# A change to a kernel

A Trainium2 kernel in Tile. Each change is traced through the code before it is run; then its result is given, and at the end why.

## The inputs

From the reference program:

~~~python
kernel_name = 'mk_sandwich_d1_jaxref_r4_72d827'
_drawn_inputs = setup_inputs
def setup_inputs(seed: int=0):
    np.random.seed(seed)
    _w = jnp.asarray
    def _L0_attn_setup():
        import jax, jax.numpy as jnp
        import numpy as np
        D_MODEL = 256
        NUM_HEADS = 16
        D_H = D_MODEL // NUM_HEADS
        BATCH, SEQ = (4, 512)
        key = jax.random.key(seed)
        kx, kq, kk, kv, ko = jax.random.split(key, 5)
        sigma = (2.0 / (D_MODEL + D_MODEL)) ** 0.5
        def trunc(k):
            return jax.random.truncated_normal(k, -3.0, 3.0, (D_MODEL, D_MODEL), dtype=jnp.float32) * sigma
        return {'x': jax.random.normal(kx, (BATCH, SEQ, D_MODEL), dtype=jnp.float32), 'Wq': trunc(kq), 'Wk': trunc(kk), 'Wv': trunc(kv), 'Wo': trunc(ko)}
    _L0_attn_in = _L0_attn_setup()
    def _L0_ffn_setup():
        import jax, jax.numpy as jnp
        import numpy as np
        ALPHA = 1.702
        LIMIT = 7.0
        TOP_K = 2
        key = jax.random.key(seed)
        ks = jax.random.split(key, 4)
        B, S, H, E, I = (2, 256, 256, 8, 512)
        return {'hidden_states': jax.random.normal(ks[0], (B, S, H), jnp.float32), 'router_weight': jax.random.normal(ks[1], (E, H), jnp.float32), 'router_bias': jnp.zeros((E,), jnp.float32), 'gate_up_proj': jax.random.normal(ks[2], (E, H, 2 * I), jnp.float32) * 0.02, 'gate_up_bias': jnp.zeros((E, 2 * I), jnp.float32), 'down_proj': jax.random.normal(ks[3], (E, I, H), jnp.float32) * 0.02, 'down_bias': jnp.zeros((E, H), jnp.float32)}
    _L0_ffn_in = _L0_ffn_setup()
    _d = {'L0_attn_x': _L0_attn_in['x'], 'L0_attn_Wq': _L0_attn_in['Wq'], 'L0_attn_Wk': _L0_attn_in['Wk'], 'L0_attn_Wv': _L0_attn_in['Wv'], 'L0_attn_Wo': _L0_attn_in['Wo'], 'L0_ffn_router_weight': _L0_ffn_in['router_weight'], 'L0_ffn_router_bias': _L0_ffn_in['router_bias'], 'L0_ffn_gate_up_proj': _L0_ffn_in['gate_up_proj'], 'L0_ffn_gate_up_bias': _L0_ffn_in['gate_up_bias'], 'L0_ffn_down_proj': _L0_ffn_in['down_proj'], 'L0_ffn_down_bias': _L0_ffn_in['down_bias']}
    _x0 = _d['L0_attn_x']
    _d['L0_attn_x'] = jax.random.normal(jax.random.fold_in(jax.random.key(seed), 1), (8, 1024, 256), dtype=_x0.dtype)
    del _x0
    return _d
def setup_inputs(seed=0):
    import zlib
    import numpy as np
    out = dict(_drawn_inputs(seed))
    spreads = {'L0_ffn_router_bias': (0.0, 0.486),
     'L0_ffn_gate_up_bias': (0.0, 0.1),
     'L0_ffn_down_bias': (0.0, 0.1)}
    factors = {}
    for name, (base, spread) in spreads.items():
        noise = np.random.default_rng([zlib.crc32(name.encode()), seed]).standard_normal(out[name].shape)
        drawn = base * np.exp(spread * noise) if base else spread * noise
        out[name] = jnp.asarray(drawn.astype(out[name].dtype))
    for name, factor in factors.items():
        out[name] = (out[name] * factor).astype(out[name].dtype)
    return out
~~~

## The kernel

This version passes the check below. Parts that the changes do not touch are left out, as marked.

~~~python
import itertools
from collections import deque
from contextlib import ExitStack
import concourse.bass as bass
import concourse.tile as tile
from concourse import mybir
from concourse.bass import ds, ts
from concourse.masks import make_identity
from concourse._compat import with_exitstack
F32 = mybir.dt.float32
AF = mybir.ActivationFunctionType
ALU = mybir.AluOpType
AX = mybir.AxisListType
PSUM = bass.MemoryType.PSUM
P = 128
EPS = 1e-5
NEG = -3.0e38
ALPHA = 1.702
LIMIT = 7.0
def lockstep(*gens):
    live = list(gens)
    while live:
        for g in list(live):
            if next(g, "end") == "end":
                live.remove(g)
# ... lines 26 to 41 left out
):
    nc = tc.nc
    B, S, D = x.shape
    H = 16
    DH = D // H
    HS = 32
    HG = P // HS
    NG = H // HG
    VS = DH + 1
    KT = D // P
    NB = S // P
    QC = 512
    NC = S // QC
    E = router_w.shape[0]
    FF = down.shape[1]
    FT = FF // P
    TB = 512
    NT = B * S // TB
    NTB = TB // P
    I32 = mybir.dt.int32
    TOPK = 2
    TS = 256
    TN = TS // P
    R = B * S + TS
    ROWS = E * R + TS
    NTILES = (B * S * TOPK - E) // TS + E
    const = ctx.enter_context(tc.tile_pool(name="const", bufs=1))
    small = ctx.enter_context(tc.tile_pool(name="small", bufs=4))
    dram = ctx.enter_context(tc.tile_pool(name="dram", bufs=1, space=bass.MemoryType.DRAM))
    x1_dram = [
        dram.tile([P, NTB, D], F32, tag=f"x1d{t}", name=f"x1d{t}") for t in range(NT)
    ]
    xs_dram = dram.tile([ROWS, D], F32, name="xsd")
    ys_dram = dram.tile([NTILES * TS, D], F32, name="ysd")
    bias_dram = dram.tile([E, P, 2 * FT + D], F32, name="biasd")
    x_t = x.rearrange("b (t n p) d -> (b t) p n d", p=P, n=NTB)
    out_t = out.rearrange("b (t n p) d -> (b t) p n d", p=P, n=NTB)
    ident = const.tile([P, P], F32, name="ident")
    make_identity(nc, ident)
    nhalf = const.tile([P, NTB], F32, name="nhalf")
    nc.gpsimd.memset(nhalf, -0.5)
    cmask = const.tile([P, QC], F32, name="cmask")
# ... lines 84 to 88 left out
    lower = const.tile([P, NTB, E, E], F32, name="lower")
# ... lines 90 to 94 left out
    upper = const.tile([P, NTB, E, E], F32, name="upper")
# ... lines 96 to 100 left out
    before = const.tile([P, P], F32, name="before")
# ... lines 102 to 106 left out
    ones = const.tile([P, P], F32, name="ones")
    nc.gpsimd.memset(ones, 1.0)
    region = const.tile([P, NTB, E], F32, name="region")
# ... lines 110 to 113 left out
    zeros = const.tile([P, TN, D], F32, name="zeros")
    nc.gpsimd.memset(zeros, 0.0)
    wT = {
        name: const.tile([P, KT, D], F32, name=f"w{name}T") for name in ("q", "k", "v", "o")
    }
    rwT = const.tile([P, KT, E], F32, name="rwT")
    rbias = const.tile([P, NTB, E], F32, name="rbias")
    slots = const.tile([P, NT, TOPK, NTB], I32, name="slots")
    is_r = const.tile([P, NT, TOPK, NTB, E], F32, name="is_r")
    chosen_w = const.tile([P, NT, TOPK, NTB], F32, name="chosen_w")
    count = const.tile([P, E], F32, name="count")
    nc.gpsimd.memset(count, 0.0)
    attn = ExitStack()
    xp = attn.enter_context(tc.tile_pool(name="xload", bufs=2))
    def load_x(b):
        xt = xp.tile([P, NB, D], F32, tag="x", name=f"x_{b}")
        for t in range(NB // NTB):
            nc.sync.dma_start(out=xt[:, ts(t, NTB), :], in_=x_t[b * (NB // NTB) + t])
        return xt
    xs = {0: load_x(0)}
    with tc.tile_pool(name="wprep", bufs=2) as wp, tc.tile_pool(
        name="wprep_ps", bufs=2, space=PSUM
    ) as wps:
        for name, w in (("q", wq), ("k", wk), ("v", wv), ("o", wo)):
            wr = wp.tile([P, KT, D], F32, tag="wr")
            nc.sync.dma_start(out=wr, in_=w.rearrange("(t p) i -> p t i", p=P))
            for kt in range(KT):
                ps = wps.tile([P, KT, P], F32, tag="wps")
# ... lines 142 to 148 left out
        rwr = wp.tile([E, D], F32, tag="rwr")
        nc.sync.dma_start(out=rwr, in_=router_w)
        ps = wps.tile([P, KT, E], F32, tag="wps")
        for kt in range(KT):
            nc.tensor.transpose(ps[:, kt, :], rwr[:, ts(kt, P)], ident[:E, :E])
        nc.vector.tensor_copy(rwT, ps)
        gubr = wp.tile([E * 2 * FT, P], F32, tag="gubr")
        nc.sync.dma_start(out=gubr, in_=gate_up_b.rearrange("e (c p) -> (e c) p", p=P))
        ps = wps.tile([P, E * 2 * FT], F32, tag="wps")
        nc.tensor.transpose(ps, gubr, ident[: E * 2 * FT, : E * 2 * FT])
        bias = wp.tile([P, E, 2 * FT + D], F32, tag="bias")
# ... lines 160 to 170 left out
    def ln_stats(src, nb):
        st = small.tile([P, NTB, 6], F32, tag="st", name="st")
        mv = small.tile([P, NTB, 2], F32, tag="mv", name="mv")
        for n in range(nb):
            nc.vector.bn_stats(st[:, n, :], src[:, n, :])
            nc.vector.bn_aggr(mv[:, n, :], st[:, n, :])
        ve = small.tile([P, NTB], F32, tag="ve", name="ve")
        nc.vector.tensor_scalar(
            ve[:, :nb], mv[:, :nb, 1:2].rearrange("p n c -> p (n c)"), EPS, None, ALU.add
        )
        rstd = small.tile([P, NTB], F32, tag="rstd", name="rstd")
        nc.gpsimd.tensor_tensor(rstd[:, :nb], ve[:, :nb], nhalf[:, :nb], ALU.pow)
        return mv, rstd
    def ln_apply(dst, src, mv, rstd, n):
        nc.vector.tensor_scalar(
            dst, src, mv[:, n, 0:1], rstd[:, n : n + 1], ALU.subtract, ALU.mult
        )
    with attn:
        ap1 = attn.enter_context(tc.tile_pool(name="attn1", bufs=1))
        ap2 = attn.enter_context(tc.tile_pool(name="attn2", bufs=2))
        ptp = attn.enter_context(tc.tile_pool(name="pt", bufs=3))
        ps_a = attn.enter_context(tc.tile_pool(name="ps_a", bufs=3, space=PSUM))
        ps_b = attn.enter_context(tc.tile_pool(name="ps_b", bufs=3, space=PSUM))
        ps_v = attn.enter_context(tc.tile_pool(name="ps_v", bufs=1, space=PSUM))
        ps_m = attn.enter_context(tc.tile_pool(name="ps_m", bufs=1, space=PSUM))
        NU = 3
        vps, qPs, kPs = [], [], []
        uns, xnTs = {}, {}
        for i in range(2):
            vp = ap1.tile([P, NB, H * VS + HS - VS], F32, name=f"vpad{i}")
            nc.gpsimd.memset(vp, 1.0)
            vps.append(vp)
        for i in range(NU):
            qPs.append(ap1.tile([P, S], F32, name=f"qP{i}"))
            kp = ap1.tile([P, S], F32, name=f"kP{i}")
            nc.gpsimd.memset(kp, 1.0)
            kPs.append(kp)
        def prep(b):
            xt = xs[b]
            xnT = ap1.tile([P, KT, S], F32, tag="xnT", name=f"xnT_{b}")
            xnTs[b] = xnT
            for t in range(NB // NTB):
                mv, rstd = ln_stats(xt[:, ts(t, NTB), :], NTB)
                yield
                xn = ap2.tile([P, NTB, D], F32, tag="xn", name=f"xn_{b}_{t}")
                for n in range(NTB):
                    ln_apply(xn[:, n, :], xt[:, t * NTB + n, :], mv, rstd, n)
                yield
                for kt in range(KT):
                    ps = ps_m.tile([P, NTB, P], F32, tag="m", name=f"xps_{b}_{t}_{kt}")
                    for n in range(NTB):
                        nc.tensor.transpose(ps[:, n, :], xn[:, n, ts(kt, P)], ident)
                    nc.scalar.copy(xnT[:, kt, ts(t, TB)], ps.rearrange("p n c -> p (n c)"))
                    yield
            for n2 in range(NB // 2):
                ps = ps_m.tile([P, 2, D], F32, tag="m", name=f"vps_{b}_{n2}")
                for k in range(2):
                    for kt in range(KT):
                        nc.tensor.matmul(
                            ps[:, k, :], lhsT=xnT[:, kt, ts(2 * n2 + k, P)], rhs=wT["v"][:, kt, :],
                            start=(kt == 0), stop=(kt == KT - 1),
                        )
                nc.scalar.copy(
                    vps[b % 2][:, ts(n2, 2), : H * VS].rearrange(
                        "p n (h c) -> p n h c", c=VS
                    )[:, :, :, :DH],
                    ps.rearrange("p n (h d) -> p n h d", d=DH),
                )
                yield
        def project(b):
            for g2 in range(NG // 2):
                for name in ("q", "k"):
                    un = ap1.tile([P, S], F32, tag=f"un{name}{g2}", name=f"un{name}_{b}_{g2}")
                    uns[b, g2, name] = un
                    for c in range(NC):
                        ps = ps_m.tile([P, QC], F32, tag="m", name=f"pj{name}_{b}_{g2}_{c}")
                        for kt in range(KT):
                            nc.tensor.matmul(
                                ps, lhsT=wT[name][:, kt, ts(g2, P)], rhs=xnTs[b][:, kt, ts(c, QC)],
                                start=(kt == 0), stop=(kt == KT - 1),
                            )
                        nc.scalar.copy(un[:, ts(c, QC)], ps)
                        yield
        def spread(u):
            b, g = divmod(u, NG)
            for name, dsts in (("q", qPs), ("k", kPs)):
                for hh in range(HG):
                    nc.sync.dma_start(
                        out=dsts[u % NU][ds(hh * HS, DH), :],
                        in_=uns[b, g // 2, name][ds((g % 2 * HG + hh) * DH, DH), :],
                    )
        A_TILES, B_TILES = [], []
# ... lines 263 to 267 left out
        def maxima_tiles(u):
            b, g = divmod(u, NG)
            qP, kP = qPs[u % NU], kPs[u % NU]
            mx = ap2.tile([P, HG, NB, NC], F32, tag="mx", name=f"mx_{u}")
            nc.gpsimd.memset(mx, NEG)
            def rows(c):
                n = QC // P
                nm = ap2.tile([P, HG, n], F32, tag="nm", name=f"nm_{u}_{c}")
                nc.vector.tensor_reduce(nm, mx[:, :, ts(c, n), :], AX.X, ALU.max, negate=True)
                yield
                ps = ps_m.tile([HG * n, P], F32, tag="m", name=f"nmps_{u}_{c}")
                nc.tensor.transpose(ps, nm.rearrange("p h i -> p (h i)"), ident)
                nmT = ap2.tile([HG * n, P], F32, tag="nmT", name=f"nmT_{u}_{c}")
                nc.vector.tensor_copy(nmT, ps)
                for hh in range(HG):
                    nc.sync.dma_start(
                        out=qP[hh * HS + DH : hh * HS + DH + 1, ts(c, QC)].rearrange(
                            "o (i q) -> o i q", q=P
                        ),
                        in_=nmT[ts(hh, n), :],
                    )
                yield
            left = {c: sum(i * P // QC == c for i, _, _ in A_TILES) for c in range(NC)}
            def head(k, hh):
                i, c, w = A_TILES[k]
                r = ds(hh * HS, DH)
                ps = ps_a.tile([P, QC], F32, tag="a", name=f"sa_{u}_{k}_{hh}")
                def scores():
                    nc.tensor.matmul(
                        ps[:, :w], lhsT=qP[r, ts(i, P)], rhs=kP[r, ds(c * QC, w)],
                        start=True, stop=True,
                    )
                def reduce():
                    m = mx[:, hh, i, c : c + 1]
                    if c == i * P // QC:
                        nc.vector.tensor_tensor_reduce(
                            out=ps[:, :w], in0=ps[:, :w], in1=cmask[:, QC - w :],
                            scale=1.0, scalar=NEG, op0=ALU.add, op1=ALU.max, accum_out=m,
                        )
                    else:
                        nc.vector.tensor_reduce(m, ps[:, :w], AX.X, ALU.max)
                return scores, reduce
            def done(k):
                c = A_TILES[k][0] * P // QC
                left[c] -= 1
                if not left[c]:
                    back.appendleft(rows(c))
            return head, done
        def values_tiles(u):
            b, g = divmod(u, NG)
            qP, kP, vp = qPs[u % NU], kPs[u % NU], vps[b % 2]
            state = {}
            def head(k, hh):
                c, j, off = B_TILES[k]
                if k not in state:
                    state[k] = ptp.tile([P, HG, QC], F32, tag="pT", name=f"pT_{u}_{k}")
                pT = state[k]
                r = ds(hh * HS, VS)
                ps = ps_b.tile([P, QC], F32, tag="b", name=f"sb_{u}_{k}_{hh}")
                def scores():
                    nc.tensor.matmul(
                        ps[:, off:], lhsT=kP[r, ts(j, P)], rhs=qP[r, ds(c * QC + off, QC - off)],
                        start=True, stop=True,
                    )
                def exps():
                    nc.scalar.activation(pT[:, hh, off:], ps[:, off:], AF.Exp)
                return scores, exps
            def masked(k):
                c, j, off = B_TILES[k]
                if j * P >= c * QC:
                    d = state[k][:, :, off : off + P]
                    nc.gpsimd.affine_select(
                        out=d, in_=d, compare_op=ALU.is_ge, fill=0.0,
                        base=0, pattern=[[0, HG], [1, P]], channel_multiplier=-1,
                    )
            def weighted(k):
                c, j, off = B_TILES[k]
                last = j == (c + 1) * QC // P - 1
                if j == 0:
                    state["av"] = ps_v.tile([P, QC], F32, tag="v", name=f"av_{u}_{c}")
                av, pT = state["av"], state.pop(k)
                for hh in range(HG):
                    nc.tensor.matmul(
                        av[ds(hh * HS, HS), off:],
                        lhsT=vp[:, j, ds((g * HG + hh) * VS, HS)],
                        rhs=pT[:, hh, off:],
                        start=(j == 0), stop=last,
                    )
                if last:
                    avs = ap2.tile([P, QC], F32, tag="avs", name=f"avs_{u}_{c}")
                    nc.scalar.copy(avs, av)
                    back.appendleft(normalize(u, c, avs))
            return head, masked, weighted
        a_toks = {}
        def normalize(u, c, avs):
            b, g = divmod(u, NG)
            n = QC // P
            if (b, c) not in a_toks:
                a_toks[b, c] = ap2.tile([P, n, H, DH], F32, tag=f"atok{c}", name=f"atok_{b}_{c}")
            a = a_toks[b, c]
            ps = ps_m.tile([P, n, P], F32, tag="m", name=f"avt_{u}_{c}")
            for i in range(n):
                nc.tensor.transpose(ps[:, i, :], avs[:, ts(i, P)], ident)
            ph = ps.rearrange("p i (h r) -> p i h r", r=HS)
            rec = ap2.tile([P, n, HG], F32, tag="rec", name=f"rec_{u}_{c}")
            nc.vector.reciprocal(rec, ph[:, :, :, DH : DH + 1].rearrange("p i h o -> p i (h o)"))
            nc.vector.tensor_tensor(
                a[:, :, ts(g, HG), :], ph[:, :, :, :DH],
                rec.unsqueeze(3).to_broadcast([P, n, HG, DH]), ALU.mult,
            )
            if g == NG - 1:
                back.appendleft(finish(b, c))
            yield
        def finish(b, c):
            a = a_toks.pop((b, c)).rearrange("p n h d -> p n (h d)")
            aT = ap2.tile([P, KT, QC], F32, tag="aT", name=f"aT_{b}_{c}")
            for kt in range(KT):
                ps = ps_m.tile([P, NTB, P], F32, tag="m", name=f"aps_{b}_{c}_{kt}")
                for n in range(NTB):
                    nc.tensor.transpose(ps[:, n, :], a[:, n, ts(kt, P)], ident)
                nc.scalar.copy(aT[:, kt, :], ps.rearrange("p n q -> p (n q)"))
                yield
            y = ap2.tile([P, NTB, D], F32, tag="y", name=f"y_{b}_{c}")
            for n2 in range(NTB // 2):
                ps = ps_m.tile([P, 2, D], F32, tag="m", name=f"yps_{b}_{c}_{n2}")
                for k in range(2):
                    for kt in range(KT):
                        nc.tensor.matmul(
                            ps[:, k, :], lhsT=aT[:, kt, ts(n2 * 2 + k, P)], rhs=wT["o"][:, kt, :],
                            start=(kt == 0), stop=(kt == KT - 1),
                        )
                nc.scalar.copy(y[:, ts(n2, 2), :], ps)
                yield
            mv, rstd = ln_stats(y, NTB)
            yield
            for n in range(NTB):
                ln_apply(y[:, n, :], y[:, n, :], mv, rstd, n)
            nc.gpsimd.tensor_tensor(y, y, xs[b][:, ts(c, NTB), :], ALU.add)
            nc.sync.dma_start(out=x1_dram[b * NC + c], in_=y)
            back.appendleft(route(b * NC + c, y))
            yield
        def route(t, x1):
            mv, rstd = ln_stats(x1, NTB)
            yield
            xn = ap2.tile([P, NTB, D], F32, tag="xn2", name=f"xn2_{t}")
            for n in range(NTB):
                ln_apply(xn[:, n, :], x1[:, n, :], mv, rstd, n)
            yield
            xT = ap1.tile([P, KT, TB], F32, tag="xT", name=f"xT_{t}")
            for kt in range(KT):
                ps = ps_m.tile([P, NTB, P], F32, tag="m", name=f"x2ps_{t}_{kt}")
                for n in range(NTB):
                    nc.tensor.transpose(ps[:, n, :], xn[:, n, ts(kt, P)], ident)
                nc.scalar.copy(xT[:, kt, :], ps.rearrange("p n c -> p (n c)"))
                yield
            lps = ps_m.tile([P, NTB, E], F32, tag="m", name=f"lps_{t}")
            for n in range(NTB):
                for kt in range(KT):
                    nc.tensor.matmul(
                        lps[:, n, :], lhsT=xT[:, kt, ts(n, P)], rhs=rwT[:, kt, :],
                        start=(kt == 0), stop=(kt == KT - 1),
                    )
            lg = ap2.tile([P, NTB, E], F32, tag="lg", name=f"lg_{t}")
            nc.vector.tensor_tensor(lg, lps, rbias, ALU.add)
            mx = small.tile([P, NTB], F32, tag="lmx", name="lmx")
            nc.vector.tensor_reduce(mx, lg, AX.X, ALU.max)
# ... lines 434 to 436 left out
            sc = ap2.tile([P, NTB, E], F32, tag="sc", name=f"sc_{t}")
# ... lines 438 to 440 left out
            yield
            sm = small.tile([P, NTB], F32, tag="lsm", name="lsm")
            nc.vector.tensor_reduce(sm, sc, AX.X, ALU.add)
            nc.vector.reciprocal(sm, sm)
            nc.vector.tensor_tensor(
                sc, sc, sm.unsqueeze(2).to_broadcast([P, NTB, E]), ALU.mult
            )
            rank = ap2.tile([P, NTB, E], F32, tag="rank", name=f"rank_{t}")
            s_j = sc.unsqueeze(2).to_broadcast([P, NTB, E, E])
            s_e = sc.unsqueeze(3).to_broadcast([P, NTB, E, E])
            gt = ap1.tile([P, NTB, E, E], F32, tag="gt", name=f"gt_{t}")
            ge = ap1.tile([P, NTB, E, E], F32, tag="ge", name=f"ge_{t}")
            nc.vector.tensor_tensor(gt, s_j, s_e, ALU.is_gt)
            nc.vector.tensor_tensor(ge, s_j, s_e, ALU.is_ge)
            nc.vector.tensor_tensor(gt, gt, upper, ALU.mult)
            nc.vector.tensor_tensor(ge, ge, lower, ALU.mult)
            nc.vector.tensor_tensor(ge, ge, gt, ALU.add)
            nc.vector.tensor_reduce(rank, ge, AX.X, ALU.add)
            yield
            chosen = ap2.tile([P, NTB, E], F32, tag="chosen", name=f"chosen_{t}")
            for r in range(TOPK):
                nc.vector.tensor_scalar(is_r[:, t, r], rank, float(r), None, ALU.is_equal)
            nc.vector.tensor_scalar(chosen, rank, float(TOPK), None, ALU.is_lt)
            cps = ps_m.tile([P, 2, NTB, E], F32, tag="m", name=f"cps_{t}")
            for k, m in enumerate((before, ones)):
                nc.tensor.matmul(
                    cps[:, k].rearrange("p n e -> p (n e)"), lhsT=m,
                    rhs=chosen.rearrange("p n e -> p (n e)"), start=True, stop=True,
                )
            slot = ap2.tile([P, NTB, E], F32, tag="slot", name=f"slot_{t}")
            nc.vector.tensor_tensor(slot, cps[:, 0], region, ALU.add)
            for n in range(NTB):
                nc.vector.tensor_tensor(slot[:, n, :], slot[:, n, :], count, ALU.add)
                nc.vector.tensor_tensor(count, count, cps[:, 1, n, :], ALU.add)
            yield
            for of, dst in ((slot, slots), (sc, chosen_w)):
                pick = ap2.tile([P, TOPK, NTB, E], F32, tag="pick", name=f"pick_{t}")
# ... lines 478 to 480 left out
                if dst is slots:
                    sf = ap2.tile([P, TOPK, NTB], F32, tag="sf", name=f"sf_{t}")
                    nc.vector.tensor_reduce(sf, pick, AX.X, ALU.add)
                    nc.vector.tensor_copy(slots[:, t], sf)
                else:
                    nc.vector.tensor_reduce(chosen_w[:, t], pick, AX.X, ALU.add)
            for n in range(NTB):
                for r in range(TOPK):
                    nc.gpsimd.indirect_dma_start(
                        out=xs_dram[:, :],
                        out_offset=bass.IndirectOffsetOnAxis(ap=slots[:, t, r, n : n + 1], axis=0),
                        in_=xn[:, n, :], in_offset=None,
                    )
                    yield
        back = deque()
        def pump(n):
            while n and back:
                job = back[0]
                if next(job, "end") == "end":
                    back.remove(job)
                else:
                    n -= 1
        K = len(A_TILES)
        DELAY = 2
        for _ in itertools.chain(prep(0), project(0)):
            pass
        spread(0)
        second, late = None, deque()
        for u in range(B * NG + 1):
            first = None
            if u < B * NG:
                b, g = divmod(u, NG)
                if b + 1 < B:
                    if g == 2:
                        while back:
                            pump(1)
                        xs[b + 1] = load_x(b + 1)
                        back.append(prep(b + 1))
                    if g == 3:
                        while back:
                            pump(1)
                        back.append(project(b + 1))
                if g < NG - 1:
                    spread(u + 1)
                first = maxima_tiles(u)
            for k in range(K):
                for pair in range(2):
                    heads = []
                    for i in range(2):
                        if first:
                            heads.append(first[0](k, 2 * pair + i))
                        if second:
                            heads.append(second[0](k, 2 * (1 - pair) + i))
                    for scores, _ in reversed(heads):
                        scores()
                    for _, use in heads:
                        use()
                    if not pair and (len(late) > DELAY - 1 or (late and not second)):
                        f, kk = late.popleft()
                        f(kk)
                if first:
                    first[1](k)
                if second:
                    second[1](k)
                    late.append((second[2], k))
                pump(2 if back and len(back) > 2 else 1)
            if u < B * NG and g == NG - 1 and b + 1 < B:
                while back:
                    pump(1)
                spread(u + 1)
            second = values_tiles(u) if first else None
        while late:
            f, kk = late.popleft()
            f(kk)
        while back:
            pump(1)
    m1 = ctx.enter_context(tc.tile_pool(name="moe1", bufs=1))
    m2 = ctx.enter_context(tc.tile_pool(name="moe2", bufs=2))
    m3 = ctx.enter_context(tc.tile_pool(name="moe3", bufs=3))
    ps_gu = ctx.enter_context(tc.tile_pool(name="ps_gu", bufs=4, space=PSUM))
    ps_dn = ctx.enter_context(tc.tile_pool(name="ps_dn", bufs=2, space=PSUM))
    ps_x = ctx.enter_context(tc.tile_pool(name="ps_x", bufs=2, space=PSUM))
    cnt = m1.tile([P, E], I32, name="cnt")
    nc.vector.tensor_scalar(cnt, count, float(TS - 1), None, ALU.add)
    nc.vector.tensor_scalar(cnt, cnt, TS.bit_length() - 1, None, ALU.logical_shift_right)
    ntile = m1.tile([P, E], F32, name="ntile")
    nc.vector.tensor_copy(ntile, cnt)
    ends = m1.tile([P, E], F32, name="ends")
# ... lines 569 to 573 left out
    step = m1.tile([P, E], F32, name="step")
    nc.vector.tensor_scalar(step, ntile, float(-TS), float(R), ALU.mult, ALU.add)
    itile = m1.tile([P, NTILES, E], F32, name="itile")
# ... lines 577 to 580 left out
    past = m1.tile([P, NTILES, E], F32, name="past")
# ... lines 582 to 584 left out
    tab = m1.tile([P, 2, NTILES], F32, name="tab")
# ... lines 586 to 595 left out
    itab = m1.tile([P, 2, NTILES], I32, name="itab")
    nc.vector.tensor_copy(itab, tab)
    shift = m1.tile([P, E], F32, name="shift")
# ... lines 599 to 602 left out
    moved = m1.tile([P, nr, E], F32, name="moved")
# ... lines 604 to 607 left out
    places = m1.tile([P, nr], F32, name="places")
# ... lines 609 to 612 left out
    yslots = m1.tile([P, NT, TOPK, NTB], I32, name="yslots")
    nc.vector.tensor_copy(yslots.rearrange("p t r n -> p (t r n)"), places)
    tail = m1.tile([P, E], F32, name="tail")
    nc.vector.tensor_tensor(tail, count, region[:, 0, :], ALU.add)
    itail = m1.tile([P, E], I32, name="itail")
    nc.vector.tensor_copy(itail, tail)
    def loaded(ap, most):
        return nc.values_load(
            ap, engines=[mybir.EngineType.SP], min_val=0, max_val=most,
            skip_runtime_bounds_check_because="tables made on the chip from counts of tokens",
        )
    def rows(dram_tile, at):
        return dram_tile[ds(at, TS), :].rearrange("(n p) d -> p n d", p=P)
    nc.sync.dma_start(out=rows(xs_dram, E * R), in_=zeros)
    for e in range(E):
        at = loaded(itail[0:1, e : e + 1], E * R)
        nc.sync.dma_start(out=rows(xs_dram, at), in_=zeros)
    def load_tile(i):
        e = loaded(itab[0:1, 0, i : i + 1], E - 1)
        at = loaded(itab[0:1, 1, i : i + 1], E * R)
        xs_sb = m3.tile([P, TN, D], F32, tag="xs", name=f"xs_{i}")
        nc.sync.dma_start(out=xs_sb, in_=rows(xs_dram, at))
        wg = m3.tile([P, KT, 2 * FF], F32, tag="wg", name=f"wg_{i}")
# ... lines 636 to 638 left out
        bs = m3.tile([P, 2 * FT + D], F32, tag="bs", name=f"bs_{i}")
# ... lines 640 to 642 left out
        wd = m3.tile([P, FT, D], F32, tag="wd", name=f"wd_{i}")
# ... lines 644 to 647 left out
    def turned(i, xs_sb):
        ps = ps_x.tile([P, KT, TS], F32, tag="x", name=f"xtps_{i}")
        for kt in range(KT):
            for n in range(TN):
                nc.tensor.transpose(ps[:, kt, ts(n, P)], xs_sb[:, n, ts(kt, P)], ident)
        xT = m2.tile([P, KT, TS], F32, tag="xsT", name=f"xsT_{i}")
        nc.scalar.copy(xT, ps)
        return xT
    def hidden(i, xT, wg, bs, act):
        for f in range(FT):
            ps = ps_gu.tile([P, 2, TS], F32, tag="gu", name=f"gu_{i}_{f}")
# ... lines 659 to 666 left out
            gt = m3.tile([P, TS], F32, tag="gate", name=f"gate_{i}_{f}")
# ... lines 668 to 670 left out
            sg = m3.tile([P, TS], F32, tag="sig", name=f"sig_{i}_{f}")
            nc.scalar.activation(sg, gt, AF.Sigmoid, scale=ALPHA)
            up = m3.tile([P, TS], F32, tag="up", name=f"up_{i}_{f}")
# ... lines 674 to 681 left out
    def lower_half(i, act, wd, bs):
        ps = ps_dn.tile([P, TN, D], F32, tag="dn", name=f"dn_{i}")
# ... lines 684 to 690 left out
        y = m2.tile([P, TN, D], F32, tag="ys", name=f"ys_{i}")
# ... lines 692 to 696 left out
    AHEAD = 2
# ... lines 698 to 700 left out
    for i in range(NTILES):
        if i + AHEAD < NTILES:
            loads[i + AHEAD] = load_tile(i + AHEAD)
        _, wg, bs, wd = loads.pop(i)
        act = m2.tile([P, FT, TS], F32, tag="act", name=f"act_{i}")
# ... lines 706 to 713 left out
    def load_both(t):
        x1 = m3.tile([P, NTB, D], F32, tag="x1", name=f"x1_{t}")
        nc.sync.dma_start(out=x1, in_=x1_dram[t])
        yy = m3.tile([P, TOPK, NTB, D], F32, tag="yy", name=f"yy_{t}")
        for n in range(NTB):
            for r in range(TOPK):
                nc.gpsimd.indirect_dma_start(
                    out=yy[:, r, n, :], out_offset=None, in_=ys_dram[:, :],
                    in_offset=bass.IndirectOffsetOnAxis(ap=yslots[:, t, r, n : n + 1], axis=0),
                )
        return x1, yy
    both = {t: load_both(t) for t in range(2)}
    for t in range(NT):
        if t + 2 < NT:
            both[t + 2] = load_both(t + 2)
        x1, yy = both.pop(t)
        acc = m2.tile([P, NTB, D], F32, tag="acc", name=f"acc_{t}")
# ... lines 731 to 738 left out
        mv, rstd = ln_stats(acc, NTB)
        for n in range(NTB):
            ln_apply(acc[:, n, :], acc[:, n, :], mv, rstd, n)
        o = m2.tile([P, NTB, D], F32, tag="o", name=f"o_{t}")
        nc.gpsimd.tensor_tensor(o, acc, x1, ALU.add)
        nc.sync.dma_start(out=out_t[t], in_=o)
_INS = [
# ... lines 746 to 749 left out
_OUTS = [((8, 1024, 256), "float32")]
def kernel(**inputs):
# ... lines 752 to 758 left out
    for name in _INS:
        a = _np.ascontiguousarray(inputs[name])
        arrays[f"in_{name}_dram"] = a
        args.append(
            nc.dram_tensor(
# ... lines 764 to 766 left out
    for i, (shape, dtype) in enumerate(_OUTS):
        dt = _mybir.dt.from_np(_np.dtype(dtype))
        args.append(nc.dram_tensor(f"out_{i}_dram", shape, dt, kind="ExternalOutput").ap())
# ... lines 770 to 775 left out
~~~

## The check

Each version is built for the chip and then run in the instruction-level simulator with its race detector on. The run must end, and the outputs must be finite and agree with the reference within bounds. A version can fail by a data race, a semaphore race, a deadlock, NaN or inf, wrong values, a read of memory that it has not written, or a refusal by the build. The simulator fills memory that was never written with NaN and refuses most reads of bytes that still belong to an earlier tile. Tile gives a tile its slot at its first write; tiles of one tag take their slots in the order in which the code first writes them, while other ready work may be reordered; a deadlock over slots is found when the kernel is built. The race detector takes semaphore waits and drains, with what follows from them, as order. Queue order serves between TensorE's matmuls and transposes, except in the row-tile case below; on another engine it does not order a compute instruction's write after an earlier compute instruction's read, whatever the distance. It also counts as data races, when nothing orders them, two engines on one PSUM bank and 32-partition quadrant, reads included; two matmuls from different row tiles of one tiling mode into one bank and quadrant; and two Pool instructions in which different Q7 cores both read or both write the same 16 partitions, the cores being counted from each operand's start partition. A wait on an engine's compute instruction covers its earlier compute instructions. Most reads of SBUF or PSUM bytes last written under another tensor's name are refused, padding included.

## Change 1, to the kernel above

~~~diff
--- before.py
+++ after.py
@@ -124,7 +124,7 @@
     count = const.tile([P, E], F32, name="count")
     nc.gpsimd.memset(count, 0.0)
     attn = ExitStack()
-    xp = attn.enter_context(tc.tile_pool(name="xload", bufs=2))
+    xp = attn.enter_context(tc.tile_pool(name="xload", bufs=3))
     def load_x(b):
         xt = xp.tile([P, NB, D], F32, tag="x", name=f"x_{b}")
         for t in range(NB // NTB):
@@ -168,19 +168,28 @@
         nc.sync.dma_start(out=bias_dram.rearrange("e p c -> p e c"), in_=bias)
         for n in range(NTB):
             nc.sync.dma_start(out=rbias[:, n, :], in_=router_b.partition_broadcast(P))
-    def ln_stats(src, nb):
+    def ln_steps(src, nb):
         st = small.tile([P, NTB, 6], F32, tag="st", name="st")
         mv = small.tile([P, NTB, 2], F32, tag="mv", name="mv")
         for n in range(nb):
             nc.vector.bn_stats(st[:, n, :], src[:, n, :])
             nc.vector.bn_aggr(mv[:, n, :], st[:, n, :])
+            yield 0, 0.6, 0
         ve = small.tile([P, NTB], F32, tag="ve", name="ve")
         nc.vector.tensor_scalar(
             ve[:, :nb], mv[:, :nb, 1:2].rearrange("p n c -> p (n c)"), EPS, None, ALU.add
         )
         rstd = small.tile([P, NTB], F32, tag="rstd", name="rstd")
         nc.gpsimd.tensor_tensor(rstd[:, :nb], ve[:, :nb], nhalf[:, :nb], ALU.pow)
+        yield 0, 0.3, 0
         return mv, rstd
+    def ln_stats(src, nb):
+        steps = ln_steps(src, nb)
+        while True:
+            try:
+                next(steps)
+            except StopIteration as end:
+                return end.value
     def ln_apply(dst, src, mv, rstd, n):
         nc.vector.tensor_scalar(
             dst, src, mv[:, n, 0:1], rstd[:, n : n + 1], ALU.subtract, ALU.mult
@@ -190,9 +199,8 @@
         ap2 = attn.enter_context(tc.tile_pool(name="attn2", bufs=2))
         ptp = attn.enter_context(tc.tile_pool(name="pt", bufs=3))
         ps_a = attn.enter_context(tc.tile_pool(name="ps_a", bufs=3, space=PSUM))
-        ps_b = attn.enter_context(tc.tile_pool(name="ps_b", bufs=3, space=PSUM))
+        ps_b = attn.enter_context(tc.tile_pool(name="ps_b", bufs=4, space=PSUM))
         ps_v = attn.enter_context(tc.tile_pool(name="ps_v", bufs=1, space=PSUM))
-        ps_m = attn.enter_context(tc.tile_pool(name="ps_m", bufs=1, space=PSUM))
         NU = 3
         vps, qPs, kPs = [], [], []
         uns, xnTs = {}, {}
@@ -210,20 +218,19 @@
             xnT = ap1.tile([P, KT, S], F32, tag="xnT", name=f"xnT_{b}")
             xnTs[b] = xnT
             for t in range(NB // NTB):
-                mv, rstd = ln_stats(xt[:, ts(t, NTB), :], NTB)
-                yield
+                mv, rstd = yield from ln_steps(xt[:, ts(t, NTB), :], NTB)
                 xn = ap2.tile([P, NTB, D], F32, tag="xn", name=f"xn_{b}_{t}")
                 for n in range(NTB):
                     ln_apply(xn[:, n, :], xt[:, t * NTB + n, :], mv, rstd, n)
-                yield
+                    yield 0, 0.45, 0
                 for kt in range(KT):
-                    ps = ps_m.tile([P, NTB, P], F32, tag="m", name=f"xps_{b}_{t}_{kt}")
+                    ps = ps_b.tile([P, NTB, P], F32, tag="b", name=f"xps_{b}_{t}_{kt}")
                     for n in range(NTB):
                         nc.tensor.transpose(ps[:, n, :], xn[:, n, ts(kt, P)], ident)
                     nc.scalar.copy(xnT[:, kt, ts(t, TB)], ps.rearrange("p n c -> p (n c)"))
-                    yield
+                    yield 0.5, 0, 0.6
             for n2 in range(NB // 2):
-                ps = ps_m.tile([P, 2, D], F32, tag="m", name=f"vps_{b}_{n2}")
+                ps = ps_b.tile([P, 2, D], F32, tag="b", name=f"vps_{b}_{n2}")
                 for k in range(2):
                     for kt in range(KT):
                         nc.tensor.matmul(
@@ -236,21 +243,21 @@
                     )[:, :, :, :DH],
                     ps.rearrange("p n (h d) -> p n h d", d=DH),
                 )
-                yield
+                yield 1.75, 0, 0.6
         def project(b):
             for g2 in range(NG // 2):
                 for name in ("q", "k"):
                     un = ap1.tile([P, S], F32, tag=f"un{name}{g2}", name=f"un{name}_{b}_{g2}")
                     uns[b, g2, name] = un
                     for c in range(NC):
-                        ps = ps_m.tile([P, QC], F32, tag="m", name=f"pj{name}_{b}_{g2}_{c}")
+                        ps = ps_b.tile([P, QC], F32, tag="b", name=f"pj{name}_{b}_{g2}_{c}")
                         for kt in range(KT):
                             nc.tensor.matmul(
                                 ps, lhsT=wT[name][:, kt, ts(g2, P)], rhs=xnTs[b][:, kt, ts(c, QC)],
                                 start=(kt == 0), stop=(kt == KT - 1),
                             )
                         nc.scalar.copy(un[:, ts(c, QC)], ps)
-                        yield
+                        yield 1.75, 0, 0.6
         def spread(u):
             b, g = divmod(u, NG)
             for name, dsts in (("q", qPs), ("k", kPs)):
@@ -274,8 +281,8 @@
                 n = QC // P
                 nm = ap2.tile([P, HG, n], F32, tag="nm", name=f"nm_{u}_{c}")
                 nc.vector.tensor_reduce(nm, mx[:, :, ts(c, n), :], AX.X, ALU.max, negate=True)
-                yield
-                ps = ps_m.tile([HG * n, P], F32, tag="m", name=f"nmps_{u}_{c}")
+                yield 0, 0.2, 0
+                ps = ps_b.tile([HG * n, P], F32, tag="b", name=f"nmps_{u}_{c}")
                 nc.tensor.transpose(ps, nm.rearrange("p h i -> p (h i)"), ident)
                 nmT = ap2.tile([HG * n, P], F32, tag="nmT", name=f"nmT_{u}_{c}")
                 nc.vector.tensor_copy(nmT, ps)
@@ -286,7 +293,7 @@
                         ),
                         in_=nmT[ts(hh, n), :],
                     )
-                yield
+                yield 0.1, 0.3, 0
             left = {c: sum(i * P // QC == c for i, _, _ in A_TILES) for c in range(NC)}
             def head(k, hh):
                 i, c, w = A_TILES[k]
@@ -311,7 +318,7 @@
                 c = A_TILES[k][0] * P // QC
                 left[c] -= 1
                 if not left[c]:
-                    back.appendleft(rows(c))
+                    urgent.append(rows(c))
             return head, done
         def values_tiles(u):
             b, g = divmod(u, NG)
@@ -356,7 +363,7 @@
                 if last:
                     avs = ap2.tile([P, QC], F32, tag="avs", name=f"avs_{u}_{c}")
                     nc.scalar.copy(avs, av)
-                    back.appendleft(normalize(u, c, avs))
+                    urgent.append(normalize(u, c, avs))
             return head, masked, weighted
         a_toks = {}
         def normalize(u, c, avs):
@@ -365,7 +372,7 @@
             if (b, c) not in a_toks:
                 a_toks[b, c] = ap2.tile([P, n, H, DH], F32, tag=f"atok{c}", name=f"atok_{b}_{c}")
             a = a_toks[b, c]
-            ps = ps_m.tile([P, n, P], F32, tag="m", name=f"avt_{u}_{c}")
+            ps = ps_b.tile([P, n, P], F32, tag="b", name=f"avt_{u}_{c}")
             for i in range(n):
                 nc.tensor.transpose(ps[:, i, :], avs[:, ts(i, P)], ident)
             ph = ps.rearrange("p i (h r) -> p i h r", r=HS)
@@ -376,20 +383,20 @@
                 rec.unsqueeze(3).to_broadcast([P, n, HG, DH]), ALU.mult,
             )
             if g == NG - 1:
-                back.appendleft(finish(b, c))
-            yield
+                back.append(finish(b, c))
+            yield 0.5, 0.65, 0
         def finish(b, c):
             a = a_toks.pop((b, c)).rearrange("p n h d -> p n (h d)")
             aT = ap2.tile([P, KT, QC], F32, tag="aT", name=f"aT_{b}_{c}")
             for kt in range(KT):
-                ps = ps_m.tile([P, NTB, P], F32, tag="m", name=f"aps_{b}_{c}_{kt}")
+                ps = ps_b.tile([P, NTB, P], F32, tag="b", name=f"aps_{b}_{c}_{kt}")
                 for n in range(NTB):
                     nc.tensor.transpose(ps[:, n, :], a[:, n, ts(kt, P)], ident)
                 nc.scalar.copy(aT[:, kt, :], ps.rearrange("p n q -> p (n q)"))
-                yield
+                yield 0.5, 0, 0.6
             y = ap2.tile([P, NTB, D], F32, tag="y", name=f"y_{b}_{c}")
             for n2 in range(NTB // 2):
-                ps = ps_m.tile([P, 2, D], F32, tag="m", name=f"yps_{b}_{c}_{n2}")
+                ps = ps_b.tile([P, 2, D], F32, tag="b", name=f"yps_{b}_{c}_{n2}")
                 for k in range(2):
                     for kt in range(KT):
                         nc.tensor.matmul(
@@ -397,30 +404,28 @@
                             start=(kt == 0), stop=(kt == KT - 1),
                         )
                 nc.scalar.copy(y[:, ts(n2, 2), :], ps)
-                yield
-            mv, rstd = ln_stats(y, NTB)
-            yield
+                yield 1.75, 0, 0.6
+            mv, rstd = yield from ln_steps(y, NTB)
             for n in range(NTB):
                 ln_apply(y[:, n, :], y[:, n, :], mv, rstd, n)
-            nc.gpsimd.tensor_tensor(y, y, xs[b][:, ts(c, NTB), :], ALU.add)
+                nc.gpsimd.tensor_tensor(y[:, n, :], y[:, n, :], xs[b][:, c * NTB + n, :], ALU.add)
+                yield 0, 0.45, 0
             nc.sync.dma_start(out=x1_dram[b * NC + c], in_=y)
-            back.appendleft(route(b * NC + c, y))
-            yield
+            yield from route(b * NC + c, y)
         def route(t, x1):
-            mv, rstd = ln_stats(x1, NTB)
-            yield
+            mv, rstd = yield from ln_steps(x1, NTB)
             xn = ap2.tile([P, NTB, D], F32, tag="xn2", name=f"xn2_{t}")
             for n in range(NTB):
                 ln_apply(xn[:, n, :], x1[:, n, :], mv, rstd, n)
-            yield
+                yield 0, 0.45, 0
             xT = ap1.tile([P, KT, TB], F32, tag="xT", name=f"xT_{t}")
             for kt in range(KT):
-                ps = ps_m.tile([P, NTB, P], F32, tag="m", name=f"x2ps_{t}_{kt}")
+                ps = ps_b.tile([P, NTB, P], F32, tag="b", name=f"x2ps_{t}_{kt}")
                 for n in range(NTB):
                     nc.tensor.transpose(ps[:, n, :], xn[:, n, ts(kt, P)], ident)
                 nc.scalar.copy(xT[:, kt, :], ps.rearrange("p n c -> p (n c)"))
-                yield
-            lps = ps_m.tile([P, NTB, E], F32, tag="m", name=f"lps_{t}")
+                yield 0.5, 0, 0.6
+            lps = ps_b.tile([P, NTB, E], F32, tag="b", name=f"lps_{t}")
             for n in range(NTB):
                 for kt in range(KT):
                     nc.tensor.matmul(
@@ -429,6 +434,7 @@
                     )
             lg = ap2.tile([P, NTB, E], F32, tag="lg", name=f"lg_{t}")
             nc.vector.tensor_tensor(lg, lps, rbias, ALU.add)
+            yield 0.9, 0.2, 0
             mx = small.tile([P, NTB], F32, tag="lmx", name="lmx")
             nc.vector.tensor_reduce(mx, lg, AX.X, ALU.max)
             nc.vector.tensor_tensor(
@@ -438,13 +444,14 @@
             nc.scalar.activation(
                 sc.rearrange("p n e -> p (n e)"), lg.rearrange("p n e -> p (n e)"), AF.Exp
             )
-            yield
+            yield 0, 0.4, 0.2
             sm = small.tile([P, NTB], F32, tag="lsm", name="lsm")
             nc.vector.tensor_reduce(sm, sc, AX.X, ALU.add)
             nc.vector.reciprocal(sm, sm)
             nc.vector.tensor_tensor(
                 sc, sc, sm.unsqueeze(2).to_broadcast([P, NTB, E]), ALU.mult
             )
+            yield 0, 0.5, 0
             rank = ap2.tile([P, NTB, E], F32, tag="rank", name=f"rank_{t}")
             s_j = sc.unsqueeze(2).to_broadcast([P, NTB, E, E])
             s_e = sc.unsqueeze(3).to_broadcast([P, NTB, E, E])
@@ -452,27 +459,30 @@
             ge = ap1.tile([P, NTB, E, E], F32, tag="ge", name=f"ge_{t}")
             nc.vector.tensor_tensor(gt, s_j, s_e, ALU.is_gt)
             nc.vector.tensor_tensor(ge, s_j, s_e, ALU.is_ge)
+            yield 0, 0.8, 0
             nc.vector.tensor_tensor(gt, gt, upper, ALU.mult)
             nc.vector.tensor_tensor(ge, ge, lower, ALU.mult)
+            yield 0, 0.8, 0
             nc.vector.tensor_tensor(ge, ge, gt, ALU.add)
             nc.vector.tensor_reduce(rank, ge, AX.X, ALU.add)
-            yield
+            yield 0, 0.8, 0
             chosen = ap2.tile([P, NTB, E], F32, tag="chosen", name=f"chosen_{t}")
             for r in range(TOPK):
                 nc.vector.tensor_scalar(is_r[:, t, r], rank, float(r), None, ALU.is_equal)
             nc.vector.tensor_scalar(chosen, rank, float(TOPK), None, ALU.is_lt)
-            cps = ps_m.tile([P, 2, NTB, E], F32, tag="m", name=f"cps_{t}")
+            cps = ps_b.tile([P, 2, NTB, E], F32, tag="b", name=f"cps_{t}")
             for k, m in enumerate((before, ones)):
                 nc.tensor.matmul(
                     cps[:, k].rearrange("p n e -> p (n e)"), lhsT=m,
                     rhs=chosen.rearrange("p n e -> p (n e)"), start=True, stop=True,
                 )
+            yield 0.2, 0.5, 0
             slot = ap2.tile([P, NTB, E], F32, tag="slot", name=f"slot_{t}")
             nc.vector.tensor_tensor(slot, cps[:, 0], region, ALU.add)
             for n in range(NTB):
                 nc.vector.tensor_tensor(slot[:, n, :], slot[:, n, :], count, ALU.add)
                 nc.vector.tensor_tensor(count, count, cps[:, 1, n, :], ALU.add)
-            yield
+                yield 0, 0.4, 0
             for of, dst in ((slot, slots), (sc, chosen_w)):
                 pick = ap2.tile([P, TOPK, NTB, E], F32, tag="pick", name=f"pick_{t}")
                 nc.vector.tensor_tensor(
@@ -484,6 +494,7 @@
                     nc.vector.tensor_copy(slots[:, t], sf)
                 else:
                     nc.vector.tensor_reduce(chosen_w[:, t], pick, AX.X, ALU.add)
+                yield 0, 0.6, 0
             for n in range(NTB):
                 for r in range(TOPK):
                     nc.gpsimd.indirect_dma_start(
@@ -491,69 +502,77 @@
                         out_offset=bass.IndirectOffsetOnAxis(ap=slots[:, t, r, n : n + 1], axis=0),
                         in_=xn[:, n, :], in_offset=None,
                     )
-                    yield
-        back = deque()
-        def pump(n):
-            while n and back:
-                job = back[0]
-                if next(job, "end") == "end":
-                    back.remove(job)
+                    yield 0, 0.1, 0
+        urgent, back = deque(), deque()
+        credit = [0.0, 0.0, 0.0]
+        def pump(*us):
+            for i, more in enumerate(us):
+                credit[i] = min(credit[i] + more, 1.0)
+            while (urgent or back) and min(credit) >= 0:
+                jobs = urgent or back
+                cost = next(jobs[0], None)
+                if cost is None:
+                    jobs.popleft()
                 else:
-                    n -= 1
+                    for i, c in enumerate(cost):
+                        credit[i] -= c
+        def finish_all():
+            while urgent or back:
+                jobs = urgent or back
+                if next(jobs[0], None) is None:
+                    jobs.popleft()
         K = len(A_TILES)
         DELAY = 2
-        for _ in itertools.chain(prep(0), project(0)):
-            pass
-        spread(0)
-        second, late = None, deque()
-        for u in range(B * NG + 1):
-            first = None
-            if u < B * NG:
-                b, g = divmod(u, NG)
-                if b + 1 < B:
-                    if g == 2:
-                        while back:
-                            pump(1)
+        engines = mybir.EngineType
+        with tc.manual_schedule(
+            engines={engines.PE, engines.Activation, engines.DVE, engines.Pool}
+        ):
+            for _ in itertools.chain(prep(0), project(0)):
+                pass
+            spread(0)
+            second, late = None, deque()
+            for u in range(B * NG + 1):
+                first = None
+                if u < B * NG:
+                    b, g = divmod(u, NG)
+                    if b + 1 < B and g == 1:
                         xs[b + 1] = load_x(b + 1)
                         back.append(prep(b + 1))
-                    if g == 3:
-                        while back:
-                            pump(1)
+                    if g < NG - 1:
+                        spread(u + 1)
+                    if b + 1 < B and g == 2:
                         back.append(project(b + 1))
-                if g < NG - 1:
+                    first = maxima_tiles(u)
+                for k in range(K):
+                    for pair in range(2):
+                        heads = []
+                        for i in range(2):
+                            if first:
+                                heads.append(first[0](k, 2 * pair + i))
+                            if second:
+                                heads.append(second[0](k, 2 * (1 - pair) + i))
+                        for scores, _ in reversed(heads):
+                            scores()
+                        for _, use in heads:
+                            use()
+                        if not pair and (len(late) > DELAY - 1 or (late and not second)):
+                            f, kk = late.popleft()
+                            f(kk)
+                        if pair:
+                            if first:
+                                first[1](k)
+                            if second:
+                                second[1](k)
+                                late.append((second[2], k))
+                        pump(0.45, 0.4, 0.6)
+                if u < B * NG and g == NG - 1 and b + 1 < B:
+                    finish_all()
                     spread(u + 1)
-                first = maxima_tiles(u)
-            for k in range(K):
-                for pair in range(2):
-                    heads = []
-                    for i in range(2):
-                        if first:
-                            heads.append(first[0](k, 2 * pair + i))
-                        if second:
-                            heads.append(second[0](k, 2 * (1 - pair) + i))
-                    for scores, _ in reversed(heads):
-                        scores()
-                    for _, use in heads:
-                        use()
-                    if not pair and (len(late) > DELAY - 1 or (late and not second)):
-                        f, kk = late.popleft()
-                        f(kk)
-                if first:
-                    first[1](k)
-                if second:
-                    second[1](k)
-                    late.append((second[2], k))
-                pump(2 if back and len(back) > 2 else 1)
-            if u < B * NG and g == NG - 1 and b + 1 < B:
-                while back:
-                    pump(1)
-                spread(u + 1)
-            second = values_tiles(u) if first else None
-        while late:
-            f, kk = late.popleft()
-            f(kk)
-        while back:
-            pump(1)
+                second = values_tiles(u) if first else None
+            while late:
+                f, kk = late.popleft()
+                f(kk)
+            finish_all()
     m1 = ctx.enter_context(tc.tile_pool(name="moe1", bufs=1))
     m2 = ctx.enter_context(tc.tile_pool(name="moe2", bufs=2))
     m3 = ctx.enter_context(tc.tile_pool(name="moe3", bufs=3))
~~~

### Trace

1. Hunks in order.
 - `xload` goes from 2 to 3 buffers (one more [P, 8, 256] F32 tile, 8 KiB per partition).
 - `ln_stats` becomes generator `ln_steps` plus a wrapper that drains it.
 - `ps_b` goes from 3 to 4 buffers and `ps_m` (1) disappears.
 - Every `ps_m` tile (tag "m") moves to `ps_b`, tag "b": xps, vps, pj, nmps, avt, aps, yps, x2ps, lps, cps.
 - Bare yields become cost triples, with more yields in `prep`, `finish` and `route`.
 - `rows` and `normalize` go to `urgent`; `finish` goes to the tail of `back`; `route` runs inside `finish`.
 - The residual add is split by n.
 - `pump` works on credits, and `finish_all` is new.
 - The main loop sits in `tc.manual_schedule` for PE, Activation, DVE and Pool. `load_x` and `prep` move to g == 1, `project` stays at g == 2 but after `spread`, and pumping is once per pair.

2. Space. PSUM banks: ps_a 3 + ps_b 4 + ps_v 1 = 8, where the old sum was 3 + 3 + 1 + 1 = 8. The Trainium skill gives 8 banks of 2 KiB per partition; the largest moved tiles, [P, 512] and [P, 2, 256] F32, are exactly 2 KiB. `wprep_ps` is closed before. SBUF: const about 17 KiB, x 24, attn1 about 72 (vpad 18, qP and kP 24, xnT 8, un 16, xT 4, gt and ge 2), attn2 about 56, pt 24, small under 3: about 195 KiB of 208. It fits by more than 5 KiB.

3. Generators. `return mv, rstd` inside `ln_steps` reaches `yield from` as its value, and the wrapper takes `end.value`, so `ln_stats(acc, NTB)` near the end still gets a pair. In `pump`, `cost = next(jobs[0], None)` sees only triples; no bare `yield` is left in the printed jobs. `normalize` appends to `back` while `jobs` is `urgent`, so `jobs.popleft()` removes the right job.

4. With four engines held to code order, is code order feasible for the slots? Take ps_b. A pair writes sb1, sa1, sb0, sa0 (`reversed(heads)`), then `use()` reads all four. So two ps_b and two ps_a tiles are live, and both are read before the next pair. The steps for xps, vps, pj, nmps, avt, aps, yps, x2ps and lps write and read their tile before yielding.
 The exception is cps: it is written, then `yield 0.2, 0.5, 0`, then four `yield 0, 0.4, 0` between its reads. About five pumps pass, hence around ten later ps_b tiles. Those need 2 slots at a time, cps holds 1, and an urgent nmps or avt tile comes after a pair's tiles have been read. The peak is 3 of 4. A strictly rotating slot order would make the fourth tile after cps wait for cps, but slots are taken from a free pool, so the three others keep cycling. No cycle follows.

5. The other slots. ps_a: 2 live of 3. ps_v: av of c is copied by `nc.scalar.copy(avs, av)` before the next j == 0. pT: when `exps` of k starts, `late` holds k−2 and k−1, so 3 live of 3; `weighted(k−2)` is issued after pair 0, before pT of k+1 is first written. xT, gt and ge have one buffer, but `back` runs one job to its end before the next. `finish` now contains `route`, so y and xn2 do not overlap across jobs beyond two buffers.

6. x tiles. Weighted products of unit (b−1, 3) end two tiles into unit (b, 1): at the end of (b, 0) `late` has 2 entries, popped at k = 0 and k = 1. So finish(b−1, 1) enters `back` after prep(b+1), while x_{b−1}, x_b and x_{b+1} are all live. Three buffers hold them. load_x(b+2) comes at (b+1, 1), after `finish_all()` at the end of (b, 3) ran finish(b−1, 1). The slot of x_{b−1} is then released in earlier code. Closed by `bufs=3` together with that `finish_all()`.

7. vps. prep(b+1) writes `vps[(b+1) % 2]`, the tile of b−1. The last reads come in (b, 1) at k = 1, pair 0, the third pair. Before its first vps write, prep has two ln passes of 2.7 and two apply passes of 1.8 DVE cost: 9.0 in all, against at most 1.0 stored plus 0.4 per pump. That takes about 20 pumps, so the overwrite lies far after the third pair.

8. un and xnT, one buffer each. At (b, 2) `spread(u + 1)` for g = 3 precedes `back.append(project(b + 1))`, and it is the last reader of un of b. At g == 3, `finish_all()` precedes `spread(u + 1)`, which needs uns[b+1, 0]; so the keys exist and the data is written in code order. xnT of b+1 is first written in prep(b+1), after project(b) has ended.

9. The row of maxima. `rows(c)` must write row DH of qP before the values scores of that c read 17 rows. Tile counts per c are 4 and 8 under causality, K = 12; the lists themselves are in lines left out. The last rows job is pushed at k = 11, pair 1, just before a pump. Worst credit for PE is −1.75 after the previous pump. Then come −1.3 (k = 11), −0.85, −0.4, and +0.05 at k = 1, pair 0 of the next unit. DVE has recovered by then, so both steps (0.2, then 0.3) go out there.
 From unit 0 to unit 1 the old schedule issued the second step after k = 0 of the next unit, so the late group could not start at once there either. With groups of at least 4 values tiles, the second group starts at k = 4 or later. FIFO `urgent` puts this rows job ahead of the normalize pushed at k = 1. At a batch's end `finish_all` issues it earlier. The order holds, and the DMA dependence is Tile's.

10. qP reuse: spread(u+1) writes qP[(u+1) % 3], last read by the values of u−2 in unit u−1. The kP row DH keeps its memset 1.0, since spread writes only DH rows. mx has two buffers: mx_u needs mx_{u−2}, whose rows job ended early in unit u−1.

11. a_toks. Three batches on one atok tag would need three slots. The first normalize of (b+1, c) comes in unit (b+1, 1) or later, and finish(b−1, c) ended with unit (b, 3), so two are live.

12. Races and operands. The split add is Pool on SBUF only, `y[:, n, :]` and `xs[b][:, c * NTB + n, :]`, the same elements as before and all 128 partitions. PSUM readers stay Activation and DVE. A ps_b bank passes from row-tiled scores to full-array transposes only after a reader has waited on the earlier writes, which orders the row tiles. cps has a bank to itself while DVE reads it.

13. Tail. For b = 7 there is no `finish_all` at g = 3, but no load or spread follows. The drained `late` pushes the last normalize, and the final `finish_all()` runs it and the finish jobs it appends, before `count` and `slots` are used. Several lines of `route` are left out; the printed ones keep the arithmetic order.

14. Weighing. The riskiest new access is cps, held in ps_b across yields under fixed engine order; the 4 buffers against a peak of 3 close it. Next is the late finish(b−1, 1), closed by three x buffers and `finish_all`. What remains is the exact behaviour of `manual_schedule`. The forecast is a pass.

Verdict before the run: it passes the check (chance of passing: 85 in 100).

### Result

The version passed the check.

## Why change 1 passed

A near version deadlocked:

~~~text
DeadlockException: Deadlock detected!
Tile y_7_0_16473 (needed by I-16479, InstTensorCopy from kernel.py::406) is waiting for a slot of tag 'y' of pool 'attn2' (bufs=2); all of that tag's slots are held by y_6_1_14708, y_7_1_16410.
If the tiles on a line above must be live at the same time, raise bufs= for their tag or give some of them another tag.
  line 789, in kernel: with _tile.TileContext(nc) as tc:
~~~

From that version to this one:

~~~diff
--- before.py
+++ after.py
@@ -319,5 +319,5 @@
                 left[c] -= 1
                 if not left[c]:
-                    back.appendleft(rows(c))
+                    urgent.append(rows(c))
             return head, done
         def values_tiles(u):
@@ -364,5 +364,5 @@
                     avs = ap2.tile([P, QC], F32, tag="avs", name=f"avs_{u}_{c}")
                     nc.scalar.copy(avs, av)
-                    back.appendleft(normalize(u, c, avs))
+                    urgent.append(normalize(u, c, avs))
             return head, masked, weighted
         a_toks = {}
@@ -384,5 +384,5 @@
             )
             if g == NG - 1:
-                back.appendleft(finish(b, c))
+                back.append(finish(b, c))
             yield 0.5, 0.65, 0
         def finish(b, c):
@@ -412,6 +412,5 @@
                 yield 0, 0.45, 0
             nc.sync.dma_start(out=x1_dram[b * NC + c], in_=y)
-            back.appendleft(route(b * NC + c, y))
-            yield 0, 0, 0
+            yield from route(b * NC + c, y)
         def route(t, x1):
             mv, rstd = yield from ln_steps(x1, NTB)
@@ -505,21 +504,22 @@
                     )
                     yield 0, 0.1, 0
-        back = deque()
+        urgent, back = deque(), deque()
         credit = [0.0, 0.0, 0.0]
         def pump(*us):
             for i, more in enumerate(us):
                 credit[i] = min(credit[i] + more, 1.0)
-            while back and min(credit) >= 0:
-                job = back[0]
-                cost = next(job, None)
+            while (urgent or back) and min(credit) >= 0:
+                jobs = urgent or back
+                cost = next(jobs[0], None)
                 if cost is None:
-                    back.remove(job)
+                    jobs.popleft()
                 else:
                     for i, c in enumerate(cost):
                         credit[i] -= c
         def finish_all():
-            while back:
-                if next(back[0], None) is None:
-                    back.popleft()
+            while urgent or back:
+                jobs = urgent or back
+                if next(jobs[0], None) is None:
+                    jobs.popleft()
         K = len(A_TILES)
         DELAY = 2
~~~

Manual scheduling keeps PE, Activation, DVE and Pool in code order, and tag `y` has two slots. So code order may never write a third `y` while two earlier ones still have accesses to come that wait on that write or on work behind it. Two lines keep that: `back.append(finish(b, c))` queues a finish job behind the running one, and `jobs = urgent or back` always resumes the oldest. Only `rows` and `normalize`, which take no `y`, may cut in. `yield from route(b * NC + c, y)` holds route, the last reader of `y`, in the same job.

The near version had `back.appendleft(finish(b, c))` on the only queue. The message shows the result: `y_6_1_14708` and `y_7_1_16410` hold both slots while `y_7_0_16473` waits at I-16479. Likely finish(6, 1) was suspended, finish(7, 1) was pushed over it and suspended too, then finish(7, 0) over both. Their remaining reads came later in code order than the copy into the third tile, so neither slot could be released. From 16410 to 16473 there are 63 ids, fewer than finish and route take after `y` is created, so that job had not ended. The rule comes from the message and the code. No program was built, so nothing reached a chip.

The trace in hindsight. The forecast was right. Step 5 decided it: "`back` runs one job to its end before the next", so `y` and xn2 stay within two buffers. That is the near version's failure, though step 14 ranked cps as riskiest and named x tiles next. Three details are false, none of them deciding. Step 1 says that `project` stays at g == 2, but the old code appended it at g == 3 and the new one at g == 2. Step 2 puts const at about 17 KiB, but the printed tiles make about 21, `is_r` alone being 4 KiB; the sum still fits. Step 4 puts four `yield 0, 0.4, 0` between the reads of cps, but the fourth follows the last read. Steps 6 and 14 assume that c = 0 comes first, in lists that are left out; the ids of `y_7_1_16410` and `y_7_0_16473` make c = 1 first likely. With the indices swapped, step 6's argument still holds: whichever finish comes last is drained by `finish_all()`. The pass settles the doubt about `manual_schedule` for this build, the cps slots and the SBUF total.

To carry over. When generator jobs share slots under a fixed engine order, check whether a new job can cut ahead of a suspended one that holds a tile of the same tag; count the suspended holders against `bufs`.
